# Front-end pipeline: reordering the hand-off around token tiles 2 to 4 on the scalar, vector and tensor engines before the steady loop

A Trainium2 kernel in raw Bass, reviewed for correctness before it was run.

## The reference

~~~python
import numpy as np
import jax
import jax.numpy as jnp
def _softmax(x, axis=-1):
    return jax.nn.softmax(x, axis=axis)
def _gelu(x):
    return jax.nn.gelu(x, approximate=True)
def _silu(x):
    return jax.nn.silu(x)
def _sigmoid(x):
    return jax.nn.sigmoid(x)
def _layernorm(x, axis=-1, eps=1e-05):
    m = jnp.mean(x, axis=axis, keepdims=True)
    v = jnp.var(x, axis=axis, keepdims=True)
    return (x - m) / jnp.sqrt(v + eps)
def _scatter_add(tgt, idx, src, axis=0):
    return tgt.at[idx].add(src)
def _segment_sum(src, seg, n):
    return jax.ops.segment_sum(src, seg, n)
kernel_name = 'mk_recurrent_d1_jaxref_r2_9564ea'
def setup_inputs(seed: int=0):
    np.random.seed(seed)
    _w = jnp.asarray
    def _L0_attn_setup():
        import jax, jax.numpy as jnp
        import numpy as np
        D_MODEL = 1024
        N_HEADS = 16
        HEAD_DIM = D_MODEL // N_HEADS
        SCALE = HEAD_DIM ** (-0.5)
        key = jax.random.key(seed)
        ks = jax.random.split(key, 9)
        B, L, D = (4, 2048, D_MODEL)
        s = 1.0 / np.sqrt(D)
        inp = {'x': jax.random.normal(ks[0], (B, L, D), dtype=jnp.float32)}
        inp['Wq'] = jax.random.normal(ks[1], (D, D), dtype=jnp.float32) * s
        inp['bq'] = jnp.zeros((D,), dtype=jnp.float32)
        inp['Wk'] = jax.random.normal(ks[2], (D, D), dtype=jnp.float32) * s
        inp['bk'] = jnp.zeros((D,), dtype=jnp.float32)
        inp['Wv'] = jax.random.normal(ks[3], (D, D), dtype=jnp.float32) * s
        inp['bv'] = jnp.zeros((D,), dtype=jnp.float32)
        inp['Wo'] = jax.random.normal(ks[4], (D, D), dtype=jnp.float32) * s
        inp['bo'] = jnp.zeros((D,), dtype=jnp.float32)
        return inp
    _L0_attn_in = _L0_attn_setup()
    def _L0_ffn_setup():
        import jax, jax.numpy as jnp
        import numpy as np
        E = 8
        K = 2
        CAP = 256
        H = 1024
        F = 4096
        key = jax.random.key(seed)
        ks = jax.random.split(key, 6)
        inp = {'hidden_states': jax.random.normal(ks[0], (2, 512, H), jnp.float32), 'router_w': jax.random.normal(ks[1], (E, H), jnp.float32) * (0.01 / np.sqrt(H)), 'w1': jax.random.normal(ks[2], (F, H), jnp.float32) * (1.0 / np.sqrt(H)), 'b1': jax.random.normal(ks[3], (F,), jnp.float32) * 0.01, 'w2': jax.random.normal(ks[4], (H, F), jnp.float32) * (1.0 / np.sqrt(F)), 'b2': jax.random.normal(ks[5], (H,), jnp.float32) * 0.01}
        return inp
    _L0_ffn_in = _L0_ffn_setup()
    _d = {'L0_attn_x': _L0_attn_in['x'], 'L0_attn_Wq': _L0_attn_in['Wq'], 'L0_attn_bq': _L0_attn_in['bq'], 'L0_attn_Wk': _L0_attn_in['Wk'], 'L0_attn_bk': _L0_attn_in['bk'], 'L0_attn_Wv': _L0_attn_in['Wv'], 'L0_attn_bv': _L0_attn_in['bv'], 'L0_attn_Wo': _L0_attn_in['Wo'], 'L0_attn_bo': _L0_attn_in['bo'], 'L0_ffn_router_w': _L0_ffn_in['router_w'], 'L0_ffn_w1': _L0_ffn_in['w1'], 'L0_ffn_b1': _L0_ffn_in['b1'], 'L0_ffn_w2': _L0_ffn_in['w2'], 'L0_ffn_b2': _L0_ffn_in['b2']}
    _x0 = _d['L0_attn_x']
    _d['L0_attn_x'] = jax.random.normal(jax.random.fold_in(jax.random.key(seed), 1), (4, 1024, 1024), dtype=_x0.dtype)
    del _x0
    return _d
def reference(L0_attn_x, L0_attn_Wq, L0_attn_bq, L0_attn_Wk, L0_attn_bk, L0_attn_Wv, L0_attn_bv, L0_attn_Wo, L0_attn_bo, L0_ffn_router_w, L0_ffn_w1, L0_ffn_b1, L0_ffn_w2, L0_ffn_b2):
    def _L0_attn_ref(x, Wq, bq, Wk, bk, Wv, bv, Wo, bo):
        import jax, jax.numpy as jnp
        import numpy as np
        D_MODEL = 1024
        N_HEADS = 16
        HEAD_DIM = D_MODEL // N_HEADS
        SCALE = HEAD_DIM ** (-0.5)
        B, L, D = x.shape
        H, Hd = (N_HEADS, HEAD_DIM)
        q = jnp.einsum('bld,ed->ble', x, Wq) + bq
        k = jnp.einsum('bld,ed->ble', x, Wk) + bk
        v = jnp.einsum('bld,ed->ble', x, Wv) + bv
        phi_q = jax.nn.elu(q) + 1.0
        phi_k = jax.nn.elu(k) + 1.0
        phi_q = phi_q.reshape(B, L, H, Hd)
        phi_k = phi_k.reshape(B, L, H, Hd)
        v = v.reshape(B, L, H, Hd)
        kv_sum = jnp.cumsum(phi_k * v, axis=1)
        context = (phi_q * kv_sum).reshape(B, L, D) * SCALE
        return jnp.einsum('bld,ed->ble', context, Wo) + bo
    def _L0_ffn_ref(hidden_states, router_w, w1, b1, w2, b2):
        import jax, jax.numpy as jnp
        import numpy as np
        E = 8
        K = 2
        CAP = 256
        H = 1024
        F = 4096
        orig_shape = hidden_states.shape
        x = hidden_states.reshape(-1, H)
        N = x.shape[0]
        logits = x @ router_w.T
        probs = jax.nn.softmax(logits, axis=-1)
        top_p, top_i = jax.lax.top_k(probs, K)
        expert_flat = top_i.T.reshape(-1)
        probs_flat = top_p.T.reshape(-1)
        token_idx = jnp.tile(jnp.arange(N), K)
        onehot = (expert_flat[:, None] == jnp.arange(E)[None, :]).astype(jnp.int32)
        pos = jnp.take_along_axis(jnp.cumsum(onehot, axis=0), expert_flat[:, None], axis=1)[:, 0] - 1
        keep = pos < CAP
        dest = expert_flat * CAP + pos
        dest_m = jnp.where(keep, dest, E * CAP)
        buf = jnp.zeros((E * CAP, H), x.dtype).at[dest_m].set(x[token_idx], mode='drop')
        h = jax.nn.gelu(buf @ w1.T + b1, approximate=False) @ w2.T + b2
        gathered = jnp.where(keep[:, None], h[jnp.where(keep, dest, 0)], 0.0) * probs_flat[:, None]
        out = jnp.zeros_like(x).at[token_idx].add(gathered)
        return out.reshape(orig_shape)
    x = L0_attn_x
    xn = _layernorm(x, axis=-1)
    s = _L0_attn_ref(xn, L0_attn_Wq, L0_attn_bq, L0_attn_Wk, L0_attn_bk, L0_attn_Wv, L0_attn_bv, L0_attn_Wo, L0_attn_bo)
    g = _silu(_L0_ffn_ref(xn, L0_ffn_router_w, L0_ffn_w1, L0_ffn_b1, L0_ffn_w2, L0_ffn_b2))
    x = x + s * g
    return x
_drawn_inputs = setup_inputs
def setup_inputs(seed=0):
    import zlib
    import numpy as np
    out = dict(_drawn_inputs(seed))
    spreads = {'L0_attn_bq': (0.0, 0.432),
     'L0_attn_bk': (0.0, 0.333),
     'L0_attn_bv': (0.0, 0.1),
     'L0_attn_bo': (0.0, 2.0)}
    factors = {'L0_ffn_b1': 8.0, 'L0_ffn_b2': 8.0}
    for name, (base, spread) in spreads.items():
        noise = np.random.default_rng([zlib.crc32(name.encode()), seed]).standard_normal(out[name].shape)
        drawn = base * np.exp(spread * noise) if base else spread * noise
        out[name] = jnp.asarray(drawn.astype(out[name].dtype))
    for name, factor in factors.items():
        out[name] = (out[name] * factor).astype(out[name].dtype)
    return out
~~~

## The kernel before

This version passed the check below.

Parts that the change does not touch are left out, as marked.

~~~python
from contextlib import ExitStack
import numpy as np
import concourse.bass as bass
from concourse import mybir
F32 = mybir.dt.float32
F16 = mybir.dt.float16
I32 = mybir.dt.int32
U32 = mybir.dt.uint32
ALU = mybir.AluOpType
ACT = mybir.ActivationFunctionType
AX = mybir.AxisListType
ds = bass.ds
P = 128
TOKENS, D, F = 4096, 1024, 4096
SEQ = 1024
EXPERTS, TOPK, CAPACITY = 8, 2, 256
HEAD_DIM = 64
SCALE = HEAD_DIM ** -0.5
EPS = 1e-5
TILES = TOKENS // P
TOKEN_BLOCKS = TOKENS // 512
SEQ_TILES = SEQ // P
CH = D // P
SLOTS = EXPERTS * CAPACITY
SLOT_TILES = SLOTS // P
BLOCK = 512
BLOCKS = SLOTS // BLOCK
WIDE = SLOTS + P
GROUP = 32
NO_ROW = 8192
GF = 512
ATT_GROUPS, FFN_GROUPS = D // GF, F // GF
GROUPS = ATT_GROUPS + FFN_GROUPS
HALVES = 2
STEPS = HALVES * GROUPS
QUADS = 2 * STEPS
PAIRS = 4
HALF_TILES = SLOT_TILES // HALVES
XS, WS, KVS = 2.0 ** 5, 2.0 ** 8, 2.0 ** 4
WM, CS, HS = 2.0 ** 6, 1.0, 2.0 ** 2
HI, LO = 0, 1
PASSES = ((HI, HI), (HI, LO), (LO, HI))
UP = (1, 2, 6, 7, 5, 4, 3)
DOWN = (2, 1, 6, 5, 3, 7, 4)
A_OF = {1: "11", 2: "12", 3: "S4", 4: "22", 5: "S1", 6: "S2", 7: "S3"}
B_OF = {1: "11", 2: "21", 3: "22", 4: "T4", 5: "T1", 6: "T2", 7: "T3"}
A_NAMES = ("11", "12", "S2", "S1", "S4", "S3", "22")
UP_A = [A_OF[p] for p in UP]
DOWN_A = [A_OF[p] for p in DOWN]
C11, C12, C21, C22 = range(4)
DOWN_INTO = (C11, C11, C21, C22, C12, C22, C21)
DOWN_STARTS = (True, True, False, False, False, True, False)
# ... lines 53 to 65 left out
def build(nc, x, x_t, w_kv, router, w_up, w_down, b_k, b_v, b_q, b_o, b_1, b_2, out):
    kvs_dram = nc.dram_tensor("kvs_dram", (CH, P, WIDE), F32, kind="Internal").ap()
    s_dram = nc.dram_tensor("s_dram", (SLOT_TILES, P, D), F32, kind="Internal").ap()
    meta_dram = nc.dram_tensor("meta_dram", (SLOTS, 2), I32, kind="Internal").ap()
    xop_dram = nc.dram_tensor("xop_dram", (7, P, 2, 4, BLOCK), F16, kind="Internal").ap()
    xraw_dram = nc.dram_tensor("xraw_dram", (2, P, 2, 4, 2 * BLOCK), F16, kind="Internal").ap()
    up_dram = nc.dram_tensor("up_dram", (2 * GROUPS, 7, P, 2, BLOCK), F16, kind="Internal").ap()
    up_sums = nc.dram_tensor("up_sums", (2 * GROUPS, P, 4, BLOCK), F32, kind="Internal").ap()
    down_sums = nc.dram_tensor("down_sums", (GROUPS, P, 4, 2 * BLOCK), F32, kind="Internal").ap()
    down_dram = nc.dram_tensor("down_dram", (GROUPS, 7, P, 2, 2, BLOCK), F16, kind="Internal").ap()
    x_tiles = x.rearrange("(t p) d -> t p d", p=P)
    win_dram = kvs_dram.rearrange("c p s -> p c s")
    with ExitStack() as ctx:
        def sb(name, shape, dt):
            return ctx.enter_context(nc.sbuf_tensor(name, shape, dt))
        def sem(name):
            return ctx.enter_context(nc.semaphore(name))
# ... lines 83 to 98 left out
        US, DS = 4, 3
# ... lines 100 to 109 left out
        HOLE = BLOCK // 2
        KQ = 3
# ... lines 112 to 118 left out
        X_AT = {"11": (0, 0), "21": (4, 0), "22": (4, BLOCK), "T3": (0, 3 * BLOCK), "T1": (0, 2 * BLOCK),
                "T2": (4, 2 * BLOCK), "T4": (4, 3 * BLOCK)}
        X_NAMES = list(X_AT)
# ... lines 122 to 128 left out
        UP_AT = {"11": 0, "12": 1, "22": 2, "S1": 0, "S4": 1, "S2": 2, "S3": 3}
        DOWN_AT = {"11": 0, "22": 2, "21": 3, "T2": 0, "T3": 1, "T1": 2, "T4": 3}
        LATE_UNITS = 12
        late_sums = xnT_rows[:, 8:12, HOLE:2 * HOLE]
        UNITS = [("up", k, c) for k in range(3) for c in range(2)]
# ... lines 134 to 141 left out
        G_STAGE = {"11": 0, "12": 1, "S4": 1, "22": 2, "21": 3, "S3": 3, "S2": 4, "S1": 5}
# ... lines 143 to 152 left out
        WL = 7
# ... lines 154 to 218 left out
        bank = [ctx.enter_context(nc.psum_tensor(f"pair{i}", [P, 2 * BLOCK], F32)) for i in range(4)]
# ... lines 220 to 242 left out
        stats_ready, var_ready, rstd_ready = (sem(n) for n in ("stats_ready", "var_ready", "rstd_ready"))
        kx_ready, kxhi_ready, kxlo_ready = sem("kx_ready"), sem("kxhi_ready"), sem("kxlo_ready")
        kv_summed, sums_read = sem("kv_summed"), sem("sums_read")
        rows_turned = [sem(f"rows_turned{u}") for u in range(2)]
        proj_done, proj_read = sem("proj_done"), sem("proj_read")
        kexp_ready, phik_ready = sem("kexp_ready"), sem("phik_ready")
        kv_ready, kvhi_ready, kvlo_ready = sem("kv_ready"), sem("kvhi_ready"), sem("kvlo_ready")
        win_ready, win_stored = sem("win_ready"), sem("win_stored")
        tail_stored = sem("tail_stored")
# ... lines 252 to 271 left out
        INV_XW = 1.0 / (XS * WS)
        INV_XM = 1.0 / (XS * WM)
        ORDER = tuple(range(GROUPS)) + (1, 2, 3, 4, 5, 0) + tuple(range(6, GROUPS))
        AGAIN = GROUPS + 5
# ... lines 276 to 285 left out
        DOWN_A_ORDER = tuple(DOWN_A)
# ... lines 287 to 319 left out
        X_ORDER = (0, 1, 2, 3, 6, 7, 8, 9, 10, 4, 5, 11, 14, 15, 12, 13) + tuple(range(16, 32))
        VALUES = ("11", "22", "12", "21")
        LAST = STEPS - 1
        def last_at(j, t):
            return 14 * LAST + 14 * (t // 2) + 2 * LAST_ADDS[t // 2].index(j) + t % 2
        LAST_ADDS = ((1, 2, 3, 0, 4, 5, 6), (1, 0, 2, 3, 4, 5, 6))
        LAST_TILES = (0, 1, 4, 5, 2, 3, 6, 7)
# ... lines 327 to 331 left out
        DOWN_IN_CHAIN = (False, True, True, True, True, False, False)
# ... lines 333 to 341 left out
        TRANSPOSED, KEPT = ((bank[0], bank[1]), (bank[0], bank[0]), (bank[0], bank[0])), (bank[2], bank[3])
        def turned(t, h):
            return 2 * t + h + 1
        def kept_in(t, h):
            return 6 + 2 * t + h + 1
        def split_ready(eng, q):
            eng.wait_ge(wkv_ready, q + 1)
        def all_chunks(pair):
            return pair[:, :].rearrange("p (c t) -> p c t", c=CH)
        def kept_bank(u, h):
            return bank[2 + u] if h else bank[3 - u]
        @block.sync
        def _(sp):
# ... lines 355 to 364 left out
            def load_x(t):
                if t >= 2:
                    sp.wait_ge(kxlo_ready, t - 1)
                sp.dma_start(x_in[t % 2], x_tiles[t]).then_inc(kx_loaded[t % 2], 16)
            load_x(0)
# ... lines 370 to 402 left out
            for h in (HI, LO):
                sp.dma_start(xT[1][:, h, :, :], x_hl_fourth[:, h, :], transpose=True).then_inc(rows_turned[1], 16)
            sp.wait_ge(tables_ready, 2)
            pairs = sp.value_load(loops_i[0:1, 0:1], min_val=3, max_val=TILES // 2)
# ... lines 407 to 417 left out
            def load_next(t, u):
                sp.wait_ge(kxlo_ready, t + 1)
                apart(sp)
                sp.dma_start(x_in[u], x_tiles[(t + 2) % TILES]).then_inc(kx_loaded[u], 16)
# ... lines 422 to 427 left out
            def turn_after(t, u):
                sp.wait_ge(kxlo_ready, t + 2)
                apart(sp)
                sp.wait_ge(proj_done, 4 * t)
                apart(sp)
                sp.dma_start(xT[1 - u][:, :, :, :].rearrange("p h c t -> p (h c) t"),
                             x_hl[1 - u][:, :, :].rearrange("p h d -> p (h d)"), transpose=True)\
                  .then_inc(rows_turned[1 - u], 16)
            store_sums(1, 1)
            store_sums(2, 0)
# ... lines 438 to 440 left out
            with sp.Fori(2, pairs) as g:
                for u in range(2):
                    turn_after(2 * g + u, u)
                    store_sums(2 * g + u, u)
                    load_next(2 * g + u + 1, 1 - u)
            sp.wait_ge(rows_turned[0], 16 * pairs + 16)
            apart(sp)
            sp.wait_ge(rows_turned[1], 16 * pairs)
            apart(sp)
            def load_up_op(a):
# ... lines 451 to 495 left out
            for a in range(US):
                load_up_op(a)
            sp.wait_ge(front_read, kept_in(2 * pairs, LO))
            for c, at, n in ((0, 0, BLOCK), (4, 0, 2 * BLOCK)):
                for h in (HI, LO):
# ... lines 501 to 503 left out
            at = sp.value_load(start_i[0:1, ds(last, 1)], min_val=0, max_val=SLOTS)
            sp.wait_ge(sums_read, 2 * pairs)
            sp.wait_ge(win_stored, 16 * last + 32)
            apart(sp)
# ... lines 508 to 598 left out
        def _(pool):
# ... lines 600 to 666 left out
            load_unit(0)
            pool.wait_ge(front_done, kept_in(2, LO))
            load_unit(1)
            for u in range(in_time):
# ... lines 671 to 677 left out
            def save_s(n, sums):
                half = n // GROUPS
                for c, added in sums:
                    pool.wait_ge(down_added, 14 * n + added)
                    tile = HALF_TILES * half + PAIRS * (c // 2)
                    e = slice((c % 2) * BLOCK, (c % 2 + 1) * BLOCK)
                    pool.dma_start(s_dram[tile:tile + PAIRS, :, e].rearrange("t p e -> p t e"), acc[:, :, c, :])\
                      .then_inc(s_stored, 16)
            FIRST_SUMS, LAST_SUMS = ((C11, 4), (C12, 10)), ((C22, 12), (C21, 14))
# ... lines 687 to 738 left out
        def _(act):
# ... lines 740 to 742 left out
            def high_wkv(*qs):
                for q in qs:
                    act.wait_ge(wkv_loaded[q % WL], 16 * (q // WL + 1))
                    nc.scalar.activation(wkv[:, q, HI, :], kv_stage[q % WL], ACT.Copy, scale=WS).then_inc(wkv_hi, 1)
            def high_x(u, n, to):
                act.wait_ge(kx_ready, n)
                nc.scalar.activation(to[:, HI, :], x_in[u], ACT.Copy, scale=XS).then_inc(kxhi_ready, 1)
# ... lines 750 to 754 left out
            def copy_turned(t, h):
                act.wait_ge(front_done, turned(t, h))
                copy(xT[t % 2][:, h, :, :], all_chunks(TRANSPOSED[t][h])).then_inc(front_read, 1)
            def copy_kept(t, h, at, src=None):
                act.wait_ge(front_done, kept_in(t, h))
                apart(act)
                copy(xnT[:, h, :, at], all_chunks(src or KEPT[h])).then_inc(front_read, 1)
            def exp_k(t, half):
                act.wait_ge(proj_read, 4 + 4 * t + half + 1)
                act.wait_ge(kv_ready, 2 * t + half + 1)
                e = slice(half * BLOCK, (half + 1) * BLOCK)
# ... lines 766 to 771 left out
            high_wkv(0, 1)
            high_x(0, 1, x_hl[0])
            high_wkv(2)
            copy_scores(0)
            copy_turned(0, HI)
            copy_turned(0, LO)
            high_wkv(3, 4, 5, 6, 7)
            high_x(1, 2, x_hl[1])
            copy_scores(1)
            high_wkv(8)
            copy_turned(1, HI)
            high_wkv(9)
            copy_turned(1, LO)
            exp_k(0, 0)
            exp_k(0, 1)
            high_wkv(10, 11)
            copy_scores(2)
            high_wkv(12, 13, 14)
            copy_scores(3)
            high_wkv(15)
            split_ready(act, 12)
            high_x(0, 3, x_hl_third)
            copy_scores(4)
            copy_scores(5)
            high_kv(0, 0, kv_first)
            high_kv(0, 1, kv_first)
            copy_scores(6)
            exp_k(1, 0)
            copy_scores(7)
            exp_k(1, 1)
            copy_turned(2, HI)
            split_ready(act, 15)
            high_x(1, 4, x_hl_fourth)
            copy_turned(2, LO)
            high_kv(1, 0, kv_hl)
            high_kv(1, 1, kv_hl)
            act.wait_ge(tables_ready, 1)
            copy_kept(0, HI, slice(0, P))
            copy_kept(0, LO, slice(0, P))
            act.wait_ge(tables_ready, 2)
            at = act.value_load(start_i[0:1, 2:3], min_val=0, max_val=SLOTS)
            copy_kept(1, HI, ds(at, P))
            copy_kept(1, LO, ds(at, P))
            exp_k(2, 0)
            at = act.value_load(start_i[0:1, 3:4], min_val=0, max_val=SLOTS)
            copy_kept(2, HI, ds(at, P))
            copy_kept(2, LO, ds(at, P))
            exp_k(2, 1)
            at = act.value_load(start_i[0:1, 4:5], min_val=0, max_val=SLOTS)
            copy_kept(3, HI, ds(at, P), kept_bank(0, HI))
            copy_kept(3, LO, ds(at, P), kept_bank(0, LO))
            act.wait_ge(kv_summed, 2)
            high_kv(2, 0, kv_hl)
            high_kv(2, 1, kv_hl)
            high_x(0, 5, x_hl[0])
            act.wait_ge(rows_turned[1], 32)
            act.wait_ge(tables_ready, 3)
            kept = act.value_load(start_i[0:1, TILES + 1:TILES + 2], min_val=0, max_val=SLOTS)
            tails = act.value_load(loops_i[0:1, 1:2], min_val=1, max_val=SLOT_TILES + 1)
            with act.Fori(0, tails) as n:
                at = nc.s_assert_within(kept + n * P, 0, SLOTS)
                for h in (HI, LO):
                    copy(xnT[:, h, :, ds(at, P)], zero_c[:, :].unsqueeze(2).to_broadcast((P, CH, P)))
            copy(act_scratch[:, :], zero_c[:, :]).then_inc(x_filled, 1)
            act.wait_ge(x_filled, 1)
            def tile(t, u):
                exp_k(t, 0)
                at = act.value_load(start_i[0:1, ds(t + 2, 1)], min_val=0, max_val=SLOTS)
                copy_kept(t + 1, HI, ds(at, P), kept_bank(u, HI))
                exp_k(t, 1)
                copy_kept(t + 1, LO, ds(at, P), kept_bank(u, LO))
                high_x(u, t + 3, x_hl[u])
                high_kv(t, 0, kv_hl)
                high_kv(t, 1, kv_hl)
            tile(3, 1)
            pairs = act.value_load(loops_i[0:1, 0:1], min_val=3, max_val=TILES // 2)
            with act.Fori(2, pairs) as g:
                for u in range(2):
                    tile(2 * g + u, u)
            act.wait_ge(biases_loaded, 32)
            def high_x_sum(i):
                half, s, c, b = 1 - i // 16, i % 16 // 8, i % 8 // 2, i % 2
                act.wait_ge(xsum_done, X_ORDER.index(i) + 1)
                nc.scalar.activation(x_sum(half, s, b)[:, HI, c, :], out_bank(2 * c + b), ACT.Copy).then_inc(xsum_hi, 1)
            def high_up(k, j):
                a = split_up(k, j)
                act.wait_ge(up_loaded[a % US], 16 * (a // US + 1))
                if k:
                    act.wait_ge(up_done, 7 * (k - 1) + j + 1)
                    if 2 < k < 2 * GROUPS:
                        act.wait_ge(up_saved[j], 16 * (k - 2))
                nc.scalar.activation(up_ring(j)[:, HI, :], up_at(a), ACT.Copy, scale=WM).then_inc(up_hi, 1)
            def high_down(n, j):
                d = 7 * n + j
# ... lines 866 to 888 left out
            KVQS = [(k, i) for k in range(QUADS) if is_attention(k // 2) for i in range(4)]
            KVQ_HALF = len(KVQS) // HALVES
# ... lines 891 to 1072 left out
        def _(dve):
            nc.vector.memset(nothing, 0.0).then_inc(zeros_ready, 1)
            scratch = [small[:, 0, n:n + 1] for n in range(TILES)]
            for i, (s, n) in enumerate(((logits_read, 2), (proj_read, 4), (win_stored, 48), (tail_stored, 16),
                         (kv_ready, 2), (kvlo_ready, 2), (rows_turned[0], 32))):
                nc.vector.memset(scratch[i], 0.0).then_inc(s, n)
            dve.wait_ge(router_loaded, 16)
# ... lines 1080 to 1087 left out
            def stats_x(u, n, loaded):
# ... lines 1089 to 1104 left out
                for i in range(3):
# ... lines 1106 to 1111 left out
                    nc.vector.scalar_tensor_tensor(rstd[u][:, :] if last else y, a, 1.5, y, ALU.add, ALU.mult)\
                      .then_inc(rstd_ready if last else root_step, 1)
            def norm_x(u, col, n):
                dve.wait_ge(rstd_ready, n)
                nc.vector.tensor_copy(rstd_t[:, ds(col, 1)], rstd[u][:, :])
                nc.vector.tensor_scalar(x_in[u], x_in[u], mv[u][:, 0:1], rstd[u][:, :],
                                        ALU.subtract, ALU.mult).then_inc(kx_ready, 1)
            def low_x(u, n, to):
                dve.wait_ge(kxhi_ready, n)
                nc.vector.scalar_tensor_tensor(to[:, LO, :], x_in[u], XS, to[:, HI, :],
                                               ALU.mult, ALU.subtract).then_inc(kxlo_ready, 1)
            def low_wkv(*qs):
                for q in qs:
# ... lines 1125 to 1150 left out
            def read_k(t, half):
                dve.wait_ge(proj_done, 4 * t + half + 1)
                e = half_row(half)
                nc.vector.scalar_tensor_tensor(k_raw[:, e], out_bank(half), INV_XW, bk_row[:, e],
                                               ALU.mult, ALU.add).then_inc(proj_read, 1)
            def phi_k(t, half):
                dve.wait_ge(kexp_ready, 2 * t + half + 1)
                e = half_row(half)
                nc.vector.scalar_tensor_tensor(k_exp[:, e], k_exp[:, e], 1.0,
                                               k_raw[:, e], ALU.min, ALU.add).then_inc(phik_ready, 1)
            def read_v(t, half):
                e = half_row(half)
                dve.wait_ge(proj_done, 4 * t + 2 + half + 1)
                nc.vector.scalar_tensor_tensor(v_raw[:, e], out_bank(2 + half), INV_XW, bv_row[:, e],
                                               ALU.mult, ALU.add).then_inc(proj_read, 1)
            def times_k(t, half):
                e = half_row(half)
                dve.wait_ge(proj_read, 4 + 4 * t + 2 + half + 1)
                dve.wait_ge(phik_ready, 2 * t + half + 1)
                nc.vector.tensor_tensor(v_raw[:, e], v_raw[:, e], k_exp[:, e], ALU.mult).then_inc(kv_ready, 1)
            def low_kv(t, half, to):
                e = half_row(half)
                dve.wait_ge(kvhi_ready, 2 * t + half + 1)
                nc.vector.scalar_tensor_tensor(to[:, LO, e], v_raw[:, e], KVS, to[:, HI, e],
                                               ALU.mult, ALU.subtract).then_inc(kvlo_ready, 1)
            stats_x(0, 1, 16)
            low_wkv(0)
            norm_x(0, 0, 1)
            low_wkv(1)
            low_x(0, 1, x_hl[0])
            dve.wait_ge(sums_w_done, 1)
            own.link(nc.vector.tensor_scalar(rw_sum[:, :], out_bank(7)[:, 0:EXPERTS], -1.0 / D, None, ALU.mult))
# ... lines 1183 to 1186 left out
            low_wkv(6)
            norm_x(1, 1, 2)
            low_wkv(7)
            low_x(1, 2, x_hl[1])
            dve.wait_ge(k_row_loaded, 16)
            read_k(0, 0)
# ... lines 1193 to 1201 left out
            choose(3)
            norm_x(0, 2, 3)
            low_wkv(15)
            low_x(0, 3, x_hl_third)
            choose(4)
            dve.wait_ge(v_row_loaded, 16)
            read_v(0, 0)
            read_v(0, 1)
            times_k(0, 0)
            times_k(0, 1)
# ... lines 1212 to 1220 left out
            phi_k(1, 1)
            norm_x(1, 3, 4)
            low_x(1, 4, x_hl_fourth)
            def flat4(a):
                return a[:, :, :, :].rearrange("p k e t -> p (k e t)")
# ... lines 1226 to 1241 left out
            nc.vector.tensor_copy(kept_h[:, :], kept).then_inc(kept_ready, 1)
            read_v(1, 0)
            read_v(1, 1)
            times_k(1, 0)
            dve.wait_ge(ranks_ready, 1)
# ... lines 1247 to 1290 left out
            def sums(u, t, last=False):
# ... lines 1292 to 1295 left out
                for c in range(2):
                    ins = nc.vector.scalar_tensor_tensor(
                        w[:, 4 * c:4 * c + 4, :],
                        bank[2 + u][:, c * BLOCK:(c + 1) * BLOCK].rearrange("p (c s) -> p c s", c=4), 1.0 / KVS,
                        carry[:, 4 * c:4 * c + 4].unsqueeze(2).to_broadcast((P, 4, P)), ALU.mult, ALU.add)
                ins.then_inc(sums_read, 1)
                if not last:
                    dve.wait_ge(sums_read, t)
                    nc.vector.tensor_scalar(carry[:, :], w[:, :, P - 1], go_on[:, ds(t, 1)], None, ALU.mult)\
                      .then_inc(win_ready, 1)
            def tile(t, u, g):
                read_k(t, 0)
                sums(u, t)
                stats_x(u, t + 3, 16 * g + 32)
                read_k(t, 1)
                norm_x(u, t + 2, t + 3)
                kept_columns(u, t + 2)
                places(u, t)
                phi_k(t, 0)
                phi_k(t, 1)
                low_x(u, t + 3, x_hl[u])
                for half in range(2):
                    read_v(t, half)
                    times_k(t, half)
                for half in range(2):
                    low_kv(t, half, kv_hl)
            dve.wait_ge(front_done, kept_in(0, LO))
            kept_columns(0, 2).then_inc(select_ready, 1)
            read_k(2, 0)
            for t in range(2):
                ins = places(t, t)
            ins.then_inc(tables_ready, 1)
            low_kv(1, 0, kv_hl)
            low_kv(1, 1, kv_hl)
            phi_k(2, 0)
            stats_x(0, 5, 48)
            dve.wait_ge(front_done, kept_in(1, LO))
            kept_columns(1, 3)
            sums(1, 1)
            read_k(2, 1)
            sums(0, 2)
            read_v(2, 0)
            phi_k(2, 1)
            read_v(2, 1)
            times_k(2, 0)
            times_k(2, 1)
            norm_x(0, 4, 5)
            places(0, 2)
            low_kv(2, 0, kv_hl)
            low_kv(2, 1, kv_hl)
            kept_columns(0, 4)
            low_x(0, 5, x_hl[0])
            tile(3, 1, 1)
            pairs = dve.value_load(loops_i[0:1, 0:1], min_val=3, max_val=TILES // 2)
            with dve.Fori(2, pairs) as g:
                for u in range(2):
                    tile(2 * g + u, u, g)
            def low_x_sum(i):
                half, s, c, b = 1 - i // 16, i % 16 // 8, i % 8 // 2, i % 2
                dve.wait_ge(xsum_hi, X_ORDER.index(i) + 1)
                to = x_sum(half, s, b)
                nc.vector.scalar_tensor_tensor(to[:, LO, c, :], out_bank(2 * c + b), 1.0, to[:, HI, c, :],
                                               ALU.mult, ALU.subtract).then_inc(xsum_lo, 1)
            last = 2 * pairs
            for i in X_ORDER[:4]:
                low_x_sum(i)
            sums(0, last, last=True)
            def low_up(k, j):
                a = split_up(k, j)
                dve.wait_ge(up_hi, a + 1)
                nc.vector.scalar_tensor_tensor(up_ring(j)[:, LO, :], up_at(a), WM, up_ring(j)[:, HI, :],
                                               ALU.mult, ALU.subtract).then_inc(up_w[j], 16)
            def low_down(n, j):
                d = 7 * n + j
                dve.wait_ge(down_hi, d + 1)
                nc.vector.scalar_tensor_tensor(down_ring[:, j, :, LO, :], down_stage[d % DS].rearrange("p (c n) -> p c n", c=2),
                                               WM, down_ring[:, j, :, HI, :], ALU.mult, ALU.subtract).then_inc(down_w[j], 16)
            def scale_weights():
                nc.vector.tensor_tensor(prob[:, :, :], prob[:, :, :],
                                        rstd_t[:, 0:TILES].unsqueeze(1).to_broadcast((P, TOPK, TILES)), ALU.mult)
                nc.vector.tensor_tensor(logits[:, :, :], logits[:, :, :],
                                        rstd_t[:, 0:TILES].unsqueeze(2).to_broadcast((P, TILES, EXPERTS)), ALU.mult)\
                  .then_inc(scaled, 1)
            def gate_weights():
                own = Chain(dve, dve_weights)
                dve.wait_ge(probs_ready, 1)
                own.link(nc.vector.tensor_reduce(z[:, :], logits[:, :, :], AX.X, ALU.add))
                own.link(nc.vector.reciprocal(z[:, :], z[:, :]))
                own.link(nc.vector.tensor_tensor(prob[:, :, :], prob[:, :, :], keep[:, :, :], ALU.mult))
                own.link(nc.vector.tensor_tensor(prob[:, 0, :], prob[:, 0, :], prob[:, 1, :], ALU.add))
                nc.vector.tensor_tensor(meta[:, :, 1].bitcast(F32), prob[:, 0, :], z[:, :], ALU.mult).then_inc(meta_ready, 1)
# ... lines 1387 to 1656 left out
        def _(pe):
# ... lines 1658 to 1677 left out
            def turn(t, h, src):
# ... lines 1679 to 1681 left out
                ins.then_inc(front_done, 1)
            def keep_x(t, h, src, u, to=None):
                for c in range(CH):
                    ins = mm((to or KEPT[h])[:, c * P:(c + 1) * P], src[:, h, c * P:(c + 1) * P], select[u][:, :],
                             start=True, stop=True)
                ins.then_inc(front_done, 1)
            def project_chunks(u, n, chunks, first=0, last=CH - 1):
                e = slice((n % 2) * BLOCK, (n % 2 + 1) * BLOCK)
                for c in chunks:
# ... lines 1691 to 1695 left out
            def arriving(v, *chunks, first=0):
                for c in chunks:
                    split_ready(pe, CH * v + c)
                    for n in (2 * v, 2 * v + 1):
                        project_chunks(0, n, (c,), first=first)
            pe.wait_ge(zeros_ready, 1)
            zeros = nothing.bitcast(F16)
# ... lines 1703 to 1711 left out
            pe.wait_ge(kxhi_ready, 1)
            turn(0, HI, x_hl[0])
            pe.wait_ge(kxlo_ready, 1)
            turn(0, LO, x_hl[0])
            pe.wait_ge(zeros_ready, 4)
            scores_by_token(0)
            pe.wait_ge(front_read, turned(0, LO))
            arriving(0, 0, 1)
            half_scores(1, 0)
# ... lines 1721 to 1723 left out
            scores_by_token(1)
            pe.wait_ge(proj_read, 4 + 2)
            pe.wait_ge(kxhi_ready, 2)
            turn(1, HI, x_hl[1])
            half_scores(2, 0)
            pe.wait_ge(front_read, turned(1, HI))
            pe.wait_ge(kxlo_ready, 2)
            turn(1, LO, x_hl[1])
            arriving(1, 0)
            pe.wait_ge(front_read, turned(1, LO))
            project_chunks(1, 0, range(0, 3))
            half_scores(2, 1)
            project_chunks(1, 0, range(3, 5))
            scores_by_token(2)
            arriving(1, 1)
            half_scores(3, 0)
            project_chunks(1, 0, range(5, 7))
            arriving(1, 2, 3, 4)
            project_chunks(1, 1, range(0, 1))
            half_scores(3, 1)
            arriving(1, 5)
            scores_by_token(3)
            half_scores(4, 0)
            arriving(1, 6)
            project_chunks(1, 1, range(1, 4))
            half_scores(4, 1)
            project_chunks(1, 1, range(4, 6))
            scores_by_token(4)
            half_scores(5, 0)
            arriving(1, 7)
            half_scores(5, 1)
            project_chunks(1, 1, range(6, 7))
            scores_by_token(5)
            half_scores(6, 0)
            project_chunks(1, 0, range(7, CH))
            project_chunks(1, 1, range(7, CH))
            half_scores(6, 1)
            pe.wait_ge(proj_read, 4 + 3)
            project_chunks(1, 2, range(0, 1))
            scores_by_token(6)
            half_scores(7, 0)
            project_chunks(1, 2, range(1, 3))
            half_scores(7, 1)
            project_chunks(1, 2, range(3, 5))
            scores_by_token(7)
            pe.wait_ge(proj_read, 4 + 6)
            pe.wait_ge(kxhi_ready, 3)
            turn(2, HI, x_hl_third)
            project_chunks(1, 2, range(5, CH))
            pe.wait_ge(front_read, turned(2, HI))
            pe.wait_ge(kxlo_ready, 3)
            turn(2, LO, x_hl_third)
            project_chunks(1, 3, range(0, 6))
            pe.wait_ge(chosen_ready, TOKEN_BLOCKS)
            picks = chosen[:, :, :, :].rearrange("p k e t -> p (k e t)")
            mm(out_bank(4), before[:, :], picks, start=True, stop=True)
            mm(out_bank(5), ones[:, :], picks, start=True, stop=True).then_inc(places_ready, 1)
            project_chunks(1, 3, range(6, CH))
            pe.wait_ge(front_read, turned(2, LO))
            project_chunks(0, 0, range(CH))
            project_chunks(0, 1, range(0, 2))
            pe.wait_ge(kept_ready, 1)
            pe.wait_ge(logits_read, TOKEN_BLOCKS + 2)
            mm(out_bank(6)[:, 0:TILES], before[:, :], kept_h[:, :], start=True, stop=True)
            mm(out_bank(7)[:, 0:TILES], ones[:, :], kept_h[:, :], start=True, stop=True).then_inc(ranks_ready, 1)
            project_chunks(0, 1, range(2, 7))
            def project(u, t, n):
                pe.wait_ge(proj_read, 4 * t + n + 1)
                project_chunks(u, n, range(CH))
            def sum_kv(u, par, src=kv_hl):
                for c in range(CH):
                    for h in (HI, LO):
                        ins = mm(bank[2 + u][:, c * P:(c + 1) * P], src[:, h, c * P:(c + 1) * P], upto[par][:, :],
                                 start=(h == HI), stop=(h == LO))
                ins.then_inc(kv_summed, 1)
            def tile(t, u, turns):
                pe.wait_ge(rows_turned[u], turns)
                project(u, t, 0)
                pe.wait_ge(kvlo_ready, 2 * t + 2)
                pe.wait_ge(front_read, kept_in(t, HI))
                sum_kv(u, 1 - u)
                pe.wait_ge(kxlo_ready, t + 2)
                pe.wait_ge(front_read, kept_in(t, LO))
                keep_x(t + 1, HI, x_hl[1 - u], 1 - u, kept_bank(u, HI))
                project(u, t, 1)
                pe.wait_ge(sums_read, t)
                keep_x(t + 1, LO, x_hl[1 - u], 1 - u, kept_bank(u, LO))
                project(u, t, 2)
                project(u, t, 3)
            pe.wait_ge(select_ready, 1)
            keep_x(0, HI, x_hl[0], 0)
            keep_x(0, LO, x_hl[0], 0)
            project_chunks(0, 1, range(7, CH))
            pe.wait_ge(proj_read, 4 + 7)
            project_chunks(0, 2, range(0, 1))
            pe.wait_ge(select_ready, 2)
            pe.wait_ge(front_read, kept_in(0, HI))
            keep_x(1, HI, x_hl[1], 1)
            project_chunks(0, 2, range(1, 2))
            pe.wait_ge(front_read, kept_in(0, LO))
            keep_x(1, LO, x_hl[1], 1)
            project_chunks(0, 2, range(2, 3))
            pe.wait_ge(select_ready, 3)
            pe.wait_ge(front_read, kept_in(1, HI))
            keep_x(2, HI, x_hl_third, 0)
            project_chunks(0, 2, range(3, 4))
            pe.wait_ge(front_read, kept_in(1, LO))
            keep_x(2, LO, x_hl_third, 0)
            project_chunks(0, 2, range(4, CH))
            pe.wait_ge(front_read, kept_in(2, LO))
            pe.wait_ge(tables_ready, 4)
            pe.wait_ge(kvlo_ready, 4)
            sum_kv(1, 0, src=kv_first)
            pe.wait_ge(proj_read, 4 + 8)
            project_chunks(0, 3, range(0, 1))
            pe.wait_ge(kvlo_ready, 6)
            sum_kv(0, 1)
            project_chunks(0, 3, range(1, CH))
            pe.wait_ge(kxlo_ready, 4)
            pe.wait_ge(sums_read, 1)
            keep_x(3, HI, x_hl_fourth, 1, kept_bank(0, HI))
            pe.wait_ge(sums_read, 2)
            keep_x(3, LO, x_hl_fourth, 1, kept_bank(0, LO))
            tile(3, 1, 32)
            pairs = pe.value_load(loops_i[0:1, 0:1], min_val=3, max_val=TILES // 2)
            with pe.Fori(2, pairs) as g:
                for u in range(2):
                    tile(2 * g + u, u, 16 * g + 16)
            def x_sum_product(i):
                half, s, c, b = 1 - i // 16, i % 16 // 8, i % 8 // 2, i % 2
                if i >= 8:
                    pe.wait_ge(xsum_lo, X_ORDER.index(i - 8) + 1)
                terms = (((("12", 1), ("11", 0)), (("22", 1), ("12", 0))),
                         ((("21", 1), ("22", 0)), (("11", 1),)))[s][b]
                for m, (name, plus) in enumerate(terms):
                    cc, at = (0 if name[0] == "1" else 4) + c, 2 * BLOCK * half + (BLOCK if name[1] == "2" else 0)
                    for h in (HI, LO):
                        ins = mm(out_bank(2 * c + b), (ident if plus else nident)[:, :], xnT[:, h, cc, at:at + BLOCK],
                                 start=(s == 0 and m == 0 and h == HI),
                                 stop=(m == len(terms) - 1 and h == LO), skip_group_check=True)
                ins.then_inc(xsum_done, 1)
            pe.wait_ge(front_read, kept_in(2 * pairs, LO))
            for i in range(4):
                pe.wait_ge(proj_read, 8 * pairs + (2, 2, 3, 4)[i])
                x_sum_product(i)
            for i in X_ORDER[4:6]:
                x_sum_product(i)
            pe.wait_ge(kvlo_ready, 4 * pairs + 2)
            sum_kv(0, 1)
            for i in X_ORDER[6:]:
                if i == 4:
                    pe.wait_ge(sums_read, 2 * pairs)
                x_sum_product(i)
            def product(k, j, out_to, first):
                pe.wait_ge(up_w[j], 16 * (k + 1))
                if k == 2 * GROUPS:
                    pe.wait_ge(x_loaded[j], 32)
                if k == 0:
                    pe.wait_ge(xsum_lo, (25, 26, 32, 32, 32, 32, 32)[j])
                x_in_op, w = x_op(B_OF[UP[j]]), up_ring(j)
                i = 0
                for c in range(4):
                    for a, b in PASSES:
# ... lines 1887 to 1975 left out
def kernel(L0_attn_x, L0_attn_Wq, L0_attn_bq, L0_attn_Wk, L0_attn_bk, L0_attn_Wv, L0_attn_bv, L0_attn_Wo,
# ... lines 1977 to 2003 left out
    args = [nc.dram_tensor(n, a.shape, F32, kind="ExternalInput").ap() for n, a in arrays.items()]
    out = nc.dram_tensor("out", (TOKENS, D), F32, kind="ExternalOutput").ap()
# ... lines 2006 to 2009 left out
~~~

## The change

The change tightens the hand-scheduled stretch between the prologue and the steady loop. Tile 4's normalised rows are split into high and low halves sooner: the scalar engine runs `high_x(0, 5, x_hl[0])` before its wait for the key-value sums, and the vector engine runs `norm_x` and `low_x` among the reads of tile 2's projections. On the tensor engine `tile(3, 1, 32)` is written out by hand, so that tile 3's first projections fill the time spent waiting for sums to be read and kept columns to be copied. The arithmetic is meant to stay the same.

~~~diff
--- before.py
+++ after.py
@@ -819,12 +819,12 @@
             exp_k(2, 1)
             at = act.value_load(start_i[0:1, 4:5], min_val=0, max_val=SLOTS)
             copy_kept(3, HI, ds(at, P), kept_bank(0, HI))
             copy_kept(3, LO, ds(at, P), kept_bank(0, LO))
+            high_x(0, 5, x_hl[0])
             act.wait_ge(kv_summed, 2)
             high_kv(2, 0, kv_hl)
             high_kv(2, 1, kv_hl)
-            high_x(0, 5, x_hl[0])
             act.wait_ge(rows_turned[1], 32)
             act.wait_ge(tables_ready, 3)
             kept = act.value_load(start_i[0:1, TILES + 1:TILES + 2], min_val=0, max_val=SLOTS)
             tails = act.value_load(loops_i[0:1, 1:2], min_val=1, max_val=SLOT_TILES + 1)
@@ -1334,18 +1334,18 @@
             sums(1, 1)
             read_k(2, 1)
             sums(0, 2)
             read_v(2, 0)
+            norm_x(0, 4, 5)
+            read_v(2, 1)
+            low_x(0, 5, x_hl[0])
             phi_k(2, 1)
-            read_v(2, 1)
             times_k(2, 0)
             times_k(2, 1)
-            norm_x(0, 4, 5)
             places(0, 2)
             low_kv(2, 0, kv_hl)
             low_kv(2, 1, kv_hl)
             kept_columns(0, 4)
-            low_x(0, 5, x_hl[0])
             tile(3, 1, 1)
             pairs = dve.value_load(loops_i[0:1, 0:1], min_val=3, max_val=TILES // 2)
             with dve.Fori(2, pairs) as g:
                 for u in range(2):
@@ -1838,14 +1838,29 @@
             project_chunks(0, 3, range(0, 1))
             pe.wait_ge(kvlo_ready, 6)
             sum_kv(0, 1)
             project_chunks(0, 3, range(1, CH))
+            pe.wait_ge(rows_turned[1], 32)
+            pe.wait_ge(proj_read, 4 * 3 + 1)
+            project_chunks(1, 0, range(0, 4))
             pe.wait_ge(kxlo_ready, 4)
             pe.wait_ge(sums_read, 1)
             keep_x(3, HI, x_hl_fourth, 1, kept_bank(0, HI))
+            project_chunks(1, 0, range(4, 6))
             pe.wait_ge(sums_read, 2)
             keep_x(3, LO, x_hl_fourth, 1, kept_bank(0, LO))
-            tile(3, 1, 32)
+            project_chunks(1, 0, range(6, CH))
+            project(1, 3, 1)
+            pe.wait_ge(kvlo_ready, 8)
+            pe.wait_ge(front_read, kept_in(3, HI))
+            sum_kv(1, 0)
+            pe.wait_ge(kxlo_ready, 5)
+            pe.wait_ge(front_read, kept_in(3, LO))
+            keep_x(4, HI, x_hl[0], 0, kept_bank(1, HI))
+            project(1, 3, 2)
+            pe.wait_ge(sums_read, 3)
+            keep_x(4, LO, x_hl[0], 0, kept_bank(1, LO))
+            project(1, 3, 3)
             pairs = pe.value_load(loops_i[0:1, 0:1], min_val=3, max_val=TILES // 2)
             with pe.Fori(2, pairs) as g:
                 for u in range(2):
                     tile(2 * g + u, u, 16 * g + 16)
~~~

## The check

The check is the build for the chip, then a run in the instruction-level simulator with its race detector on. The run must end, and the outputs must be finite and agree with the reference within bounds. The ways it can end:

A. it passes
B. a data race: two accesses to the same memory (SBUF, PSUM or DRAM) that nothing orders, a PSUM bank conflict among them
C. a semaphore race: a wait that different increments can meet, or an increment or clear that is not ordered with a wait and can change what the wait sees
D. deadlock or hang: instructions wait on each other for ever, whether the build finds the cycle, the simulator stops, or the run times out
E. NaN or inf turns up in an output or on the way
F. wrong values: finite, but they differ from the reference by more than the check allows
G. a read of memory that was never written or still holds another tile's data, or an access out of bounds
H. the build refuses the kernel: no space, an operand or instruction that the hardware rules do not allow, or a check of the builder such as low-precision accumulation
I. the chip stops the program with an error

## The review, before the run

**PSUM.** `project_chunks(1, 0, ...)` accumulates in the bank that `read_k(·, 0)` reads. The new `pe.wait_ge(proj_read, 4 * 3 + 1)` is 13. With the initial 4, that is `read_k(2, 0)`, the same value `project(1, 3, 0)` would wait for. The interleaved `keep_x(3, ...)` writes `kept_bank(0, HI)` = `bank[3]` and `kept_bank(0, LO)` = `bank[2]`, behind `sums_read` 1 and 2. The open projection group is therefore undisturbed. `project(1, 3, 1)` waits for 14. `sum_kv(1, 0)` into `bank[3]` still waits for `kept_in(3, HI)` = 13, and `keep_x(4, HI)` into `bank[2]` for `kept_in(3, LO)` = 14. `keep_x(4, LO)` into `bank[3]` waits for `sums_read` 3. Safe.

**Counts.** The order of `proj_read` increments is unchanged (13, 14, 15, 16), as is that of `proj_done`. `kx_ready`, `kxhi_ready` and `kxlo_ready` still reach 5 once each.

**Deadlock.** `low_x(0, 5)` now blocks the vector engine until ACT has run `high_x(0, 5)`, which follows `copy_kept(3, LO)`.
- That copy needs `keep_x(3, LO)`, which needs `sums_read` 2, `kxlo_ready` 4, `proj_read` 13 and `rows_turned[1]` 32.
- The vector engine's share comes from `sums(0, 2)`, `low_x(1, 4)` and `read_k(2, 0)`, all earlier in its program.
- The two transposes of `x_hl_fourth` come before anything shown on the sync engine that needs `kxlo_ready` 5.
- `exp_k(2, 1)` needs `proj_read` 14 and `kv_ready` 6, also earlier.
- `norm_x(0, 4, 5)` comes before `low_x`, so ACT gets `kx_ready` 5.

No cycle appears.

**x_hl[0].** The old readers `keep_x(0, ...)` finish before `front_done` reaches `kept_in(0, LO)`. The vector engine has waited for that, and ACT has waited for `kept_in(3, LO)`. `turn_after(3, 1)` still waits for `kxlo_ready` 5 and `proj_done` 12. Safe.

**upto[0].** This appears to be what `places(0, 2)` writes for `sum_kv(1, 0)`. It stays ahead of `low_kv(2, 1)`, so `kvlo_ready` 8 covers it.

**select[0], the least trustworthy place.** `keep_x(4, HI, x_hl[0], 0, kept_bank(1, HI))` multiplies by `select[0]`. For tile 4 this is written by `kept_columns(0, 4)`, which has no `select_ready` increment. PE waits for `select_ready` only up to 3, the last of these being `kept_columns(0, 2)`.

The protocol in the steady loop is indirect. In the vector engine's `tile`, `kept_columns(u, t + 2)` comes before `low_x(u, t + 3, ...)`, so PE's `wait_ge(kxlo_ready, t + 2)` in the next tile also announces the selection. The old prologue kept this: `kept_columns(0, 4)`, then `low_x(0, 5, x_hl[0])`.

The new order is `norm_x`, `read_v(2, 1)`, `low_x(0, 5)`, `phi_k`, `times_k`, `places(0, 2)`, `low_kv(2, 0)`, `low_kv(2, 1)`, `kept_columns(0, 4)`. Everything PE has waited for before `keep_x(4, HI)` is earlier than that write:
- `kxlo_ready` 5 comes from `low_x(0, 5)`.
- `kvlo_ready` 8 comes from `low_kv(2, 1)`, the statement just before `kept_columns(0, 4)`.
- `proj_read` 14 comes from `read_k(2, 1)`.
- `front_read` 13 and 14 come from ACT's copies of tile 3.

The first later vector-engine signal that PE waits for is `sums_read` 3 from `sums(1, 3)`. It stands after `keep_x(4, HI)` and protects only the LO half.

So the vector engine's write and PE's read of `select[0]` are unordered. PE spends the 16 matmuls of `sum_kv(1, 0)` after `kvlo_ready` 8, so the data may well be right by timing. A detector that follows semaphores would still report it. If PE won, it would use tile 2's selection, which is finite.

**Numerics.** Values, dtypes and shapes are unchanged.

Chances: A 8%, B 83%, C 1%, D 4%, E 0.5%, F 2%, G 1%, H 0.4%, I 0.1%.

Forecast: B

## The result

The version failed with a data race.

~~~text
RaceCondition: Single-core race (core 0)
READ(spare) without proper synchronization with prior op WRITE(spare) which is DVE instruction #304, but this READ is only synchronized with DVE instructions through #303.
Prior Instruction I-6914 : DVE TensorScalarPtr out=[dt.float16@spare_set+256:[[1024, 128], [1, 128]]] in=[dt.float32@spare_set:[[512, 128], [1, 128]], dt.float32@rank_kept_set+4:[[34, 128], [1, 1]]] op0=AluOpType.is_equal reverse0=False op1=AluOpType.bypass reverse1=False apply_transpose=False is_tensor_scalar_addr=False is_scalar_tensor_tensor=False is_tensor_tensor_scan=False negate_second_output=False 
Current Instruction I-11013 :  PE Matmult wait:S[front_read]>=14 out=[dt.float32@pair2_set:[[1024, 128], [1, 128]]] in=[dt.float16@spare_set+256:[[1024, 128], [1, 128]], dt.float16@arena_set+36864:[[67584, 128], [1, 128]]] start_tensor_calc=True stop_tensor_calc=True tile_size=(128, 128) tile_position=(0, 0) 
~~~

## The repair

A later version passed the same check. Against the failing version:

~~~diff
--- before.py
+++ after.py
@@ -1331,26 +1331,26 @@
             stats_x(0, 5, 48)
             dve.wait_ge(front_done, kept_in(1, LO))
             kept_columns(1, 3)
             sums(1, 1)
             read_k(2, 1)
             sums(0, 2)
             read_v(2, 0)
             norm_x(0, 4, 5)
             read_v(2, 1)
+            kept_columns(0, 4)
             low_x(0, 5, x_hl[0])
             phi_k(2, 1)
             times_k(2, 0)
             times_k(2, 1)
             places(0, 2)
             low_kv(2, 0, kv_hl)
             low_kv(2, 1, kv_hl)
-            kept_columns(0, 4)
             tile(3, 1, 1)
             pairs = dve.value_load(loops_i[0:1, 0:1], min_val=3, max_val=TILES // 2)
             with dve.Fori(2, pairs) as g:
                 for u in range(2):
                     tile(2 * g + u, u, g)
             def low_x_sum(i):
                 half, s, c, b = 1 - i // 16, i % 16 // 8, i % 8 // 2, i % 2
                 dve.wait_ge(xsum_hi, X_ORDER.index(i) + 1)
                 to = x_sum(half, s, b)
~~~

## Which parts matter

Each of these was run through the same check:

- only the part of the repair at lines 1340 to 1340 (from `low_x(0, 5, x_hl[0])`) of the failing version: failed with a data race, as before
- only the part of the repair at lines 1347 to 1347 (from `kept_columns(0, 4)`) of the failing version: passed the check

## Why

**Fault.** The change moved `low_x(0, 5, x_hl[0])` on the vector engine ahead of `kept_columns(0, 4)`. Before the change the order was `kept_columns(0, 4)`, then `low_x(0, 5, x_hl[0])`. `kept_columns(0, 4)` has no `then_inc` of its own at the call. The tensor engine learned that tile 4's selection was ready only because the `kxlo_ready` increment of `low_x` came later on the same engine.

**The two accesses.** The message names both.
- The write is a DVE `is_equal` of a [128, 128] block of `spare_set` against `rank_kept_set+4`. Column 4 is tile 4, so this is `kept_columns(0, 4)`, and its output at `spare_set+256` is `select[0]`.
- The read is a PE matmul with `S[front_read]>=14` and output in `pair2_set`. `kept_in(3, LO)` is 6 + 6 + 1 + 1 = 14, and `kept_bank(1, HI)` is `bank[3 - 1]`, named `pair2`. It is the first matmul of `keep_x(4, HI, x_hl[0], 0, kept_bank(1, HI))`.

**Why nothing orders them.** Before that matmul the tensor engine has waited for these vector-engine signals:
- `kxlo_ready` 5, from `low_x(0, 5)`;
- `kvlo_ready` 8, from `low_kv(2, 1)`, since the count starts at 2 and tiles 0, 1 and 2 add 2 each;
- `proj_read` 14 and `sums_read` 2, from earlier statements.

The latest of these is `low_kv(2, 1, kv_hl)`, the statement directly before `kept_columns(0, 4)`. This fits the tool's "only synchronized with DVE instructions through #303" for a write that is #304. `sums_read` 3 would cover the write, but its wait stands after `keep_x(4, HI)`.

**Repair.** It moves `kept_columns(0, 4)` to just before `low_x(0, 5, x_hl[0])`, so `pe.wait_ge(kxlo_ready, 5)` covers it again. The earlier place looks safe against the old reader of `select[0]` as well. `keep_x(2, LO, x_hl_third, 0)` precedes the rest of tile 2's third and fourth projections on the tensor engine, and `read_v(2, 0)` and `read_v(2, 1)` wait for those through `proj_done`.

**What the part runs show.** Adding the early call while keeping the late one failed as before, since the late write was still unordered. Deleting the late call alone passed. By the lines shown, that version never writes tile 4's selection: `tile(3, 1, 1)` writes selection 1, and `select[0]` is next written for tile 6. The deletion therefore silences the check by removing one of the two accesses. The added line is what keeps tile 4's selection written and ordered, so the complete move is the cure.

**Why the values still agreed with the write gone.** This is not settled. In the reference, first choices take places first and each expert holds 256. The first 640 tokens make 640 first choices over 8 experts, about 80 each if the routing is even. Tiles 2 and 4 are then probably kept whole, which would make their selections equal. This is an inference; neither the contents nor inputs with early drops were run.

**Lines not involved.** The earlier `high_x(0, 5, x_hl[0])`, the earlier `norm_x(0, 4, 5)` and the written-out tensor-engine tile are all kept by the passing repair. The written-out tile still has the `kxlo_ready` 5 wait that the old `tile(3, 1, 32)` had.

## On a chip

It can do harm on a chip: the Trainium skill's page "Trainium Architecture — The Big Picture" says the engines run independently and that unsynchronised access to the same memory is a real hazard, so the matmul could use tile 2's selection or a half-written one. The 16 matmuls of `sum_kv(1, 0)` stand between the last wait on the vector engine's `kvlo_ready` and the read, so the write may usually land first, and with these inputs an old selection may even be equal. No run on a chip is shown.

## The review in hindsight

The review named the write, the read and the letter. The deciding step was asking which semaphore announces tile 4's selection. It noted that `kept_columns(0, 4)` "has no `select_ready` increment", found in the steady loop's `tile` that `kxlo_ready` carries that news, and then saw that the new order breaks this. It listed the latest vector-engine signals that the tensor engine had taken before `keep_x(4, HI)` (not all of them: `sums_read` 2 is missing from that list) and found the last to be `low_kv(2, 1)`, "the statement just before `kept_columns(0, 4)`". The tool's #303 and #304 fit that.

Its remark that a lost race would use "tile 2's selection, which is finite" was fair. The part run without the late write passed, so a stale selection need not show in the values here. That supports its low chance for F. No real flaw bears on the forecast.

## What to carry to other kernels

When a statement that increments a semaphore is moved earlier on its engine, list the earlier writes it used to announce as well as its own output; any of them left behind is no longer ordered by that increment and has to be moved ahead of it too, or be covered by another signal that the consumer waits for. For each consumer, find the last producer statement covered by its waits and check that every buffer it reads was written no later than that. A part of a repair that makes a race report vanish by deleting the write can pass the value check too, so confirm that the data is still produced.
